# A change to a kernel

A Trainium2 kernel in Tile. Each change is traced through the code before it is run; then its result is given, and at the end why.

## The inputs

From the reference program:

~~~python
kernel_name = 'mk_seq_postln_d1_jaxref_r4_567ec6'
~~~

The reference program's inputs, by name, type and shape:

~~~text
L0_attn_x: float32 [16, 512, 256]
L0_attn_in_proj_w: float32 [1024, 256]
L0_attn_conv_w: float32 [512, 1, 4]
L0_attn_conv_b: float32 [512]
L0_attn_x_proj_w: float32 [48, 512]
L0_attn_dt_proj_w: float32 [512, 16]
L0_attn_dt_proj_b: float32 [512]
L0_attn_A_log: float32 [512, 16]
L0_attn_D: float32 [512]
L0_attn_out_proj_w: float32 [256, 512]
L0_attn_conv_b_w: float32 [512, 1, 4]
L0_attn_conv_b_b: float32 [512]
L0_attn_x_proj_b_w: float32 [48, 512]
L0_attn_dt_proj_b_w: float32 [512, 16]
L0_attn_dt_proj_b_b: float32 [512]
L0_attn_A_b_log: float32 [512, 16]
L0_attn_D_b: float32 [512]
L0_ffn_norm_g: float32 [256]
L0_ffn_norm_b: float32 [256]
L0_ffn_slot_g: float32 [256]
L0_ffn_slot_b: float32 [256]
L0_ffn_scale: float32 [1]
L0_ffn_slot_embeds: float32 [16, 64, 256]
L0_ffn_Wg: float32 [16, 256, 512]
L0_ffn_bg: float32 [16, 512]
L0_ffn_Wu: float32 [16, 256, 512]
L0_ffn_bu: float32 [16, 512]
L0_ffn_Wd: float32 [16, 512, 256]
L0_ffn_bd: float32 [16, 256]
~~~

## The kernel

This version passes the check below. Parts that the changes do not touch are left out, as marked.

~~~python
from contextlib import ExitStack
from functools import partial
import concourse.bass as bass
import concourse.tile as tile
from concourse import mybir
from concourse.masks import make_identity
from concourse._compat import with_exitstack
F32 = mybir.dt.float32
AF = mybir.ActivationFunctionType
ALU = mybir.AluOpType
AX = mybir.AxisListType
PSUM = bass.MemoryType.PSUM
DRAM = bass.MemoryType.DRAM
P = 128
L = 512
NL = L // P
DM = 256
NM = DM // P
DI = 512
ND = DI // P
NS = 16
DTR = 16
XB, XC = 32, 64
XW = XC + NS
KW = 4
NE = 16
SL = 64
NSL = NE * SL
NSC = NSL // P
FF = 512
# ... lines 31 to 36 stand in the diff
    mv = pool.tile([P, k, 2], F32, tag=f"{tag}_mv", name=f"{tag}_mv")
    rs = pool.tile([P, k], F32, tag=f"{tag}_rs", name=f"{tag}_rs")
    for i in range(k):
        nc.vector.bn_stats(st[:, i, :], src[:, i, :])
        nc.vector.bn_aggr(mv[:, i, :], st[:, i, :])
    nc.gpsimd.tensor_scalar(rs, mv[:, :, 1], EPS, None, ALU.add)
    nc.gpsimd.tensor_tensor(rs, rs, neghalf[:, :k], ALU.pow)
    return mv, rs
def seq_layers(tc, ident, neghalf, a, out):
    nc = tc.nc
    nb = a["x"].shape[0]
    with ExitStack() as ctx:
        drams = ctx.enter_context(tc.tile_pool(name="drams", bufs=1, space=DRAM))
        x1_dram = drams.tile([nb, L, DM], F32, name="x1_dram")
        x2_dram = drams.tile([nb, NM, P, L], F32, name="x2_dram")
        s_dram = drams.tile([nb, NM, P, NSL], F32, name="s_dram")
        e_dram = drams.tile([NE, nb * SL, DM], F32, name="e_dram")
        const = ctx.enter_context(tc.tile_pool(name="m_const", bufs=1))
        p1 = ctx.enter_context(tc.tile_pool(name="m_p1", bufs=1))
        p2 = ctx.enter_context(tc.tile_pool(name="m_p2", bufs=2))
        p3 = ctx.enter_context(tc.tile_pool(name="m_p3", bufs=3))
        dram = ctx.enter_context(tc.tile_pool(name="m_dram", bufs=3, space=DRAM))
        ps = ctx.enter_context(tc.tile_pool(name="m_ps", bufs=3, space=PSUM))
# ... lines 60 to 65 stand in the diff
            count[0] += 1
            if tail and count[0] % 8 >= 3:
                return tail[0].tile([P, 512], F32, tag="tps", name=name)
            return ps.tile([P, 512], F32, tag="mps", name=name)
        def load_x(b):
            xt = p2.tile([P, NL, DM], F32, tag="x", name=f"x_{b}")
# ... lines 72 to 84 stand in the diff
            return t
        side = []
        for s, m in (("f", ""), ("b", "_b")):
            w = {}
            w["cw"] = const.tile([P, ND, KW], F32, name=f"cw_{s}")
            nc.sync.dma_start(w["cw"], a[f"conv{m}_w"].rearrange("(c p) o j -> p c (o j)", p=P))
            w["cb"] = channels(a[f"conv{m}_b"], f"cb_{s}")
            w["xT"] = const.tile([P, ND, XW], F32, name=f"xpT_{s}")
            src = a[f"x_proj{m}T"].rearrange("(c p) e -> p c e", p=P)
            nc.gpsimd.memset(w["xT"], 0.0)
# ... lines 95 to 100 stand in the diff
            w["A"] = const.tile([P, ND, NS], F32, name=f"A_{s}")
            nc.sync.dma_start(w["A"], a[f"A{m}_log"].rearrange("(c p) n -> p c n", p=P))
            nc.scalar.activation(w["A"], w["A"], AF.Exp)
            nc.vector.tensor_scalar(w["A"], w["A"], -1.0, None, ALU.mult)
            w["Ah"] = const.tile([P, ND, NS], F32, name=f"Ah_{s}")
            nc.vector.tensor_scalar(w["Ah"], w["A"], 0.5, None, ALU.mult)
            d = channels(a[f"D{m}"], f"D_{s}")
            w["diagD"] = const.tile([P, ND, P], F32, name=f"diagD_{s}")
            for c in range(ND):
# ... lines 110 to 192 stand in the diff
                pz = bank(f"pz_{q}")
                nc.tensor.matmul(
# ... lines 195 to 204 stand in the diff
                if r == 0:
                    edge, o, i = slice(L - 1, L), rr[:, 0 : L - 1][:, ::-1], slice(1, L)
                    ins = [t[:, i][:, ::-1] for t in (dt, pz)]
                else:
# ... lines 209 to 243 stand in the diff
                    dt, rr, du = v[c]
                    db = p3.tile([P, 2, L], F32, tag="db", name=f"db_{q}_{c}")
                    nc.gpsimd.tensor_tensor(db, du.unsqueeze(1).to_broadcast([P, 2, L]), bs, ALU.mult)
                    hg = p3.tile([P, 2, L], F32, tag="hg", name=f"hg_{q}_{c}", bufs=4)
                    for j in range(2):
                        s = slice(n + j, n + j + 1)
                        h = ps_h.tile([P, L], F32, tag="h", name=f"h_{q}_{c}_{j}")
                        nc.scalar.activation(h, dt, AF.Exp, scale=w["A"][:, c, s])
                        th = p3.tile([P, L], F32, tag="th", name=f"th_{q}_{c}_{j}")
                        nc.scalar.activation(th, rr, AF.Tanh, bias=LN_1E12 / 2, scale=w["Ah"][:, c, s])
                        if r == 0:
                            nc.vector.tensor_tensor_scan(h, h, db[:, j, :], 0.0, ALU.mult, ALU.add)
                        else:
                            nc.vector.tensor_tensor_scan(
                                h[:, ::-1], h[:, ::-1], db[:, j, ::-1], 0.0, ALU.mult, ALU.add
# ... lines 259 to 298 stand in the diff
        def moe_setup():
            sg, sb = channels(a["slot_g"], "slot_g"), channels(a["slot_b"], "slot_b")
            scale = const.tile([P, 1], F32, name="scale")
# ... lines 302 to 348 stand in the diff
                    for c in range(ND):
                        nc.tensor.matmul(
                            po[:, i * DM : (i + 1) * DM],
                            y[:, c, lc * P : (lc + 1) * P],
                            outT[:, c, :],
# ... lines 354 to 428 stand in the diff
            for ep in range(lo, hi):
                e0 = 2 * ep
                needs += [("Wg", e0), ("Wg", e0 + 1)]
                for e in (e0, e0 + 1):
                    needs += [("Wu", e), ("Wd", e)]
            got, used = {}, [0]
            def prefetch():
                while len(got) < min(used[0] + 3, len(needs)):
                    key, e = needs[len(got)]
                    t = p2.tile([P, 4 * DM], F32, tag="W", name=f"{key}_{g}_{e}", bufs=3)
                    src = a[key][e]
                    k = src.shape[0] // P
                    t = t.rearrange("p (k f) -> p k f", k=k)
                    nc.sync.dma_start(t, src.rearrange("(k p) f -> p k f", p=P))
                    got[key, e] = t
            def load_slots(ep):
                st = p1.tile([P, NM, 2, 2 * SL], F32, tag="st", name=f"st_{g}_{ep}")
                for k in range(NM):
                    nc.sync.dma_start(
                        st[:, k, :, :],
# ... lines 449 to 460 stand in the diff
                    for fc in range(NF):
                        for k in range(NM):
                            nc.tensor.matmul(
                                pg[:, fc * P : (fc + 1) * P],
                                got["Wg", e][:, k, fc * P : (fc + 1) * P],
                                st[:, k, :, j * SL : (j + 1) * SL],
# ... lines 467 to 524 stand in the diff
                nc.sync.dma_start(
# ... lines 526 to 634 stand in the diff
    const = ctx.enter_context(tc.tile_pool(name="const", bufs=1))
    ident = const.tile([P, P], F32, name="ident")
    make_identity(nc, ident)
    neghalf = const.tile([P, NSC], F32, name="neghalf")
    nc.gpsimd.memset(neghalf, -0.5)
    seq_layers(tc, ident, neghalf, a, out)
_ATTN = [
    "x", "conv_w", "conv_b", "dt_proj_b", "A_log", "D",
# ... lines 643 to 645 left out
_FFN = [
    "norm_g", "norm_b", "slot_g", "slot_b", "scale", "slot_embeds", "Wg", "bg", "Wu", "bu", "Wd", "bd",
]
def kernel(**inputs):
    import numpy as _np
    import concourse.bacc as _bacc
    from concourse.bass_utils import run_bass_kernel_spmd as _run
# ... lines 653 to 656 left out
    arrays, args = {}, {}
# ... lines 658 to 660 left out
        args[name] = nc.dram_tensor(
            f"in_{name}_dram", v.shape, mybir.dt.from_np(v.dtype), kind="ExternalInput"
        ).ap()
    shape = given["x"].shape
# ... lines 665 to 669 left out
~~~

## The check

Each version is built for the chip and then run in the instruction-level simulator with its race detector on. The run must end, and the outputs must be finite and agree with the reference within bounds. A version can fail by a data race, a semaphore race, a deadlock, NaN or inf, wrong values, a read of memory that it has not written, or a refusal by the build. The simulator fills memory that was never written with NaN and refuses most reads of bytes that still belong to an earlier tile. Tile gives a tile its slot at its first write; tiles of one tag take their slots in the order in which the code first writes them, while other ready work may be reordered; a deadlock over slots is found when the kernel is built. The race detector takes semaphore waits and drains, with what follows from them, as order. Queue order serves between TensorE's matmuls and transposes, except in the row-tile case below; on another engine it does not order a compute instruction's write after an earlier compute instruction's read, whatever the distance. It also counts as data races, when nothing orders them, two engines on one PSUM bank and 32-partition quadrant, reads included; two matmuls from different row tiles of one tiling mode into one bank and quadrant; and two Pool instructions in which different Q7 cores both read or both write the same 16 partitions, the cores being counted from each operand's start partition. A wait on an engine's compute instruction covers its earlier compute instructions. Most reads of SBUF or PSUM bytes last written under another tensor's name are refused, padding included.

## Change 1, to the kernel above

~~~diff
--- before.py
+++ after.py
@@ -31,6 +31,7 @@
 NF = FF // P
 EPS = 1e-5
 LN_1E12 = 27.631021115928547
+HOLD = -1
 def row_stats(nc, pool, src, neghalf, tag):
     k = src.shape[1]
     st = pool.tile([P, k, 6], F32, tag=f"{tag}_st", name=f"{tag}_st")
@@ -60,6 +61,7 @@
         scan_psum = ctx.enter_context(ExitStack())
         ps_acc = scan_psum.enter_context(tc.tile_pool(name="m_acc", bufs=2, space=PSUM))
         ps_h = scan_psum.enter_context(tc.tile_pool(name="m_h", bufs=3, space=PSUM))
+        BANKS = 3
         tail = []
         count = [0]
         def bank(name):
@@ -72,13 +74,9 @@
             nc.sync.dma_start(xt, a["x"][b].rearrange("(c p) d -> p c d", p=P))
             return xt
         xs = {0: load_x(0)}
-        inT = const.tile([P, NM, 2 * DI], F32, name="inT")
-        nc.sync.dma_start(inT, a["in_projT"].rearrange("(k p) e -> p k e", p=P))
         outT = const.tile([P, ND, DM], F32, name="outT")
         unit = const.tile([XW, 1], F32, name="unit")
         nc.vector.tensor_copy(unit, ident[:XW, DTR : DTR + 1])
-        halfI = const.tile([P, P], F32, name="halfI")
-        nc.vector.tensor_scalar(halfI, ident, 0.5, None, ALU.mult)
         def channels(src, name):
             t = const.tile([P, src.shape[0] // P], F32, name=name)
             nc.sync.dma_start(t, src.rearrange("(c p) -> p c", p=P))
@@ -95,6 +93,7 @@
             nc.sync.dma_start(w["xT"][:, :, :DTR], src[:, :, :DTR])
             nc.sync.dma_start(w["xT"][:, :, XB : XB + NS], src[:, :, DTR : DTR + NS])
             nc.sync.dma_start(w["xT"][:, :, XC:XW], src[:, :, DTR + NS :])
+            nc.vector.tensor_scalar(w["xT"][:, :, XC:XW], w["xT"][:, :, XC:XW], 0.5, None, ALU.mult)
             w["dtT"] = const.tile([DTR + 1, DI], F32, name=f"dtT_{s}")
             nc.sync.dma_start(w["dtT"][:DTR, :], a[f"dt_proj{m}T"])
             nc.sync.dma_start(w["dtT"][DTR : DTR + 1, :], a[f"dt_proj{m}_b"].unsqueeze(0))
@@ -110,83 +109,97 @@
                 nc.vector.tensor_scalar(w["diagD"][:, c, :], ident, d[:, c : c + 1], None, ALU.mult)
             side.append(w)
         nc.sync.dma_start(outT, a["out_projT"].rearrange("(c p) o -> p c o", p=P))
+        def late(ins):
+            return tc.keep_in_program_order(ins)
         def taps(dst, src, w, c, last):
-            nc.scalar.activation(dst, src, AF.Identity, scale=w["cw"][:, c, KW - 1 : KW])
+            late(
+                nc.scalar.activation(
+                    dst, src, AF.Identity, bias=w["cb"][:, c : c + 1], scale=w["cw"][:, c, KW - 1 : KW]
+                )
+            )
             for j in range(1, KW):
                 o = last if j == KW - 1 else dst
-                nc.vector.scalar_tensor_tensor(
+                ins = nc.vector.scalar_tensor_tensor(
                     o[:, j:], src[:, : L - j], w["cw"][:, c, KW - 1 - j : KW - j], dst[:, j:], ALU.mult, ALU.add
                 )
+                if j == 1:
+                    late(ins)
         def project(xT, e, name):
+            wt = p3.tile([P, NM, P], F32, tag="inw", name=f"w_{name}")
+            nc.sync.dma_start(wt, a["in_projT"].rearrange("(k p) e -> p k e", p=P)[:, :, e * P : (e + 1) * P])
             pp = bank(name)
             for k in range(NM):
-                nc.tensor.matmul(
-                    pp, inT[:, k, e * P : (e + 1) * P], xT[:, k, :], start=(k == 0), stop=(k == NM - 1)
-                )
+                nc.tensor.matmul(pp, wt[:, k, :], xT[:, k, :], start=(k == 0), stop=(k == NM - 1))
             return pp
-        def prep_forward(b, out):
+        def prep_forward(b, lo, hi, out):
             xt = xs[b]
-            xT = p1.tile([P, NM, L], F32, tag="xT", name=f"xT_{b}")
-            for k in range(NM):
-                pt = bank(f"ptx_{b}_{k}")
-                for lc in range(NL):
-                    nc.tensor.transpose(
-                        pt[:, lc * P : (lc + 1) * P], xt[:, lc, k * P : (k + 1) * P], ident
-                    )
-                nc.scalar.copy(xT[:, k, :], pt)
-                yield
-            xf = p1.tile([P, ND, L], F32, tag="xf", name=f"xf_{b}")
-            for c in range(ND):
+            if lo == 0:
+                out["xT"] = p1.tile([P, NM, L], F32, tag="xT", name=f"xT_{b}")
+                for k in range(NM):
+                    yield 1
+                    pt = bank(f"ptx_{b}_{k}")
+                    for lc in range(NL):
+                        nc.tensor.transpose(
+                            pt[:, lc * P : (lc + 1) * P], xt[:, lc, k * P : (k + 1) * P], ident
+                        )
+                    yield HOLD
+                    late(nc.scalar.copy(out["xT"][:, k, :], pt))
+                out["u"] = p1.tile([P, ND, L], F32, tag="xf", name=f"xf_{b}")
+            xT, xf = out["xT"], out["u"]
+            for c in range(lo, hi):
+                yield 1
                 pp = project(xT, c, f"pin_{b}_{c}")
+                yield HOLD
                 taps(xf[:, c, :], pp, side[0], c, xf[:, c, :])
-                yield
-            for c in range(ND):
-                nc.scalar.activation(xf[:, c, :], xf[:, c, :], AF.Silu, bias=side[0]["cb"][:, c : c + 1])
-            yield
-            out.update(xT=xT, u=xf)
-            yield from project_unit(b, 0, out)
+            if hi == ND:
+                yield 0
+                late(nc.scalar.activation(xf, xf, AF.Silu))
+                yield from project_unit(b, 0, out)
         def turn_back(b, fwd, out):
             xb = p1.tile([P, ND, L], F32, tag="xb", name=f"xb_{b}")
             for c in range(ND):
+                yield 1
                 pb = bank(f"pb_{b}_{c}")
                 taps(pb, fwd["u"][:, c, :], side[1], c, xb[:, c, :])
                 nc.scalar.copy(xb[:, c, 0 : KW - 1], pb[:, 0 : KW - 1])
-                yield
             out["u"] = xb
         def prep_backward(b, fwd, out):
             xb = out["u"]
             res = p1.tile([P, ND, L], F32, tag="res", name=f"res_{b}")
             for c in range(ND):
-                nc.scalar.activation(
-                    xb[:, c, :], xb[:, c, :], AF.Silu, bias=side[1]["cb"][:, c : c + 1]
-                )
-            for c in range(ND):
+                yield 1
                 pp = project(fwd["xT"], ND + c, f"pres_{b}_{c}")
-                nc.scalar.activation(res[:, c, :], pp, AF.Silu)
-            yield
+                yield HOLD
+                late(nc.scalar.copy(res[:, c, :], pp))
+            yield 0
+            late(nc.scalar.activation(xb, xb, AF.Silu))
+            with tc.high_priority():
+                nc.scalar.activation(res, res, AF.Silu)
             out["res"] = res
             yield from project_unit(b, 1, out)
         def project_unit(b, r, out):
             w = side[r]
             q = f"{b}_{r}"
+            yield 1
             px = bank(f"px_{q}")
             for c in range(ND):
                 nc.tensor.matmul(
                     px[:XW, :], w["xT"][:, c, :], out["u"][:, c, :], start=(c == 0), stop=(c == ND - 1)
                 )
-            xd = p1.tile([XW, L], F32, tag="xd", name=f"xd_{q}")
+            yield HOLD
+            xd = p1.tile([XW, L], F32, tag=f"xd_{r}", name=f"xd_{q}")
             bc = dram.tile([2, NS, L], F32, tag="bc", name=f"bc_{q}")
             if r == 0:
-                nc.scalar.activation(xd, px[:XW, :], AF.Identity, bias=unit)
+                late(nc.scalar.activation(xd, px[:XW, :], AF.Identity, bias=unit))
             else:
-                nc.scalar.activation(xd[: XB + NS, :], px[: XB + NS, :], AF.Identity, bias=unit[: XB + NS])
+                late(nc.scalar.activation(xd[: XB + NS, :], px[: XB + NS, :], AF.Identity, bias=unit[: XB + NS]))
                 nc.scalar.copy(xd[XC:XW, :], px[XC:XW, ::-1])
             nc.sync.dma_start(bc[0], xd[XB : XB + NS, :])
             nc.sync.dma_start(bc[1], xd[XC:XW, :])
             out.update(xd=xd, bc=bc)
-            yield
         def prep_pair(b, r, p, v):
             w = side[r]
+            yield 2
             pzs = []
             for c in (2 * p, 2 * p + 1):
                 q = f"{b}_{r}_{c}"
@@ -195,10 +208,17 @@
                     pz, w["dtT"][:, c * P : (c + 1) * P], v["xd"][: DTR + 1, :], start=True, stop=True
                 )
                 pzs.append((c, q, pz))
+            yield HOLD
             dts = {}
             for c, q, pz in pzs:
                 dts[c] = dt = p2.tile([P, L], F32, tag="dt", name=f"dt_{q}", bufs=4)
-                nc.scalar.activation(dt, pz, AF.Softplus)
+                if len(dts) == 1:
+                    act = nc.scalar.activation(dt, pz, AF.Softplus)
+                    late(act)
+                else:
+                    with tc.high_priority():
+                        nc.scalar.activation(dt, pz, AF.Softplus)
+            yield HOLD
             for c, q, pz in pzs:
                 dt = dts[c]
                 rr = p2.tile([P, L], F32, tag="rr", name=f"rr_{q}", bufs=4)
@@ -209,35 +229,38 @@
                     edge, o, i = slice(0, 1), rr[:, 1:L], slice(0, L - 1)
                     ins = [t[:, i] for t in (dt, pz)]
                 nc.gpsimd.memset(rr[:, edge], 0.0)
-                nc.vector.tensor_tensor_scan(o, ins[0], ins[1], 0.0, ALU.add, ALU.max)
+                late(nc.vector.tensor_tensor_scan(o, ins[0], ins[1], 0.0, ALU.add, ALU.max))
                 du = p2.tile([P, L], F32, tag="du", name=f"du_{q}", bufs=4)
                 nc.gpsimd.tensor_tensor(du, dt, v["u"][:, c, :], ALU.mult)
                 v[c] = (dt, rr, du)
-            yield
         pending = []
         evictions = []
         def add_up(depth):
             while len(pending) > depth:
-                first, last, c, hc, accs, w, u, extra, name = pending.pop(0)
+                first, unit, last, c, hc, accs, w, u, name, done = pending.pop(0)
                 if first:
                     accs[c] = ps_acc.tile([P, L], F32, tag="acc", name=name)
                 for j in range(2):
-                    nc.tensor.matmul(
-                        accs[c], halfI, hc[:, j, :], start=(first and j == 0), stop=(last and j == 1)
-                    )
-                if first:
+                    late(
+                        nc.tensor.matmul(
+                            accs[c], ident, hc[:, j, :], start=(first and j == 0), stop=(last and j == 1)
+                        )
+                    )
+                if unit:
                     nc.tensor.matmul(accs[c], w["diagD"][:, c, :], u[:, c, :], start=False, stop=False)
-                    if extra is not None:
-                        nc.tensor.matmul(accs[c], ident, extra[:, c, :], start=False, stop=False)
+                if last:
+                    evictions.append(partial(done, c))
         def evict():
             while evictions:
                 evictions.pop(0)()
-        def scan_pair(b, r, p, v, accs, extra, beside):
+        def scan_part(b, r, p, v, accs, done, then):
+            prep.drain()
+            prep.gens += [[1, g] for g in then]
             w = side[r]
             for n in range(0, NS, 2):
                 q = f"{b}_{r}_{p}_{n}"
                 bs = p3.tile([P, 2, L], F32, tag="bs", name=f"bs_{q}")
-                cs = p3.tile([P, 2, L], F32, tag="cs", name=f"cs_{q}")
+                cs = p3.tile([P, 2, L], F32, tag="cs", name=f"cs_{q}", bufs=2)
                 for t, rows in ((bs, v["bc"][0, n : n + 2, :]), (cs, v["bc"][1, n : n + 2, :])):
                     nc.sync.dma_start(t, rows.unsqueeze(0).to_broadcast([P, 2, L]))
                 for c in (2 * p, 2 * p + 1):
@@ -259,40 +282,62 @@
                             )
                         nc.vector.scalar_tensor_tensor(hg[:, j, :], th, 1.0, h, ALU.add, ALU.mult)
                     nc.gpsimd.tensor_tensor(hg, hg, cs, ALU.mult)
-                    pending.append((n == 0, n == NS - 2, c, hg, accs, w, v["u"], extra, f"acc_{q}_{c}"))
-                    add_up(1)
+                    pending.append(
+                        (r == n == 0, n == 0, r == 1 and n == NS - 2, c, hg, accs, w, v["u"], f"acc_{q}_{c}", done)
+                    )
                     evict()
-                    while beside:
-                        if next(beside[0], "end") != "end":
-                            break
-                        beside.pop(0)
-                    work.step()
-            for g in beside:
-                for _ in g:
-                    pass
-        class Work:
+                    beside_scan()
+                    add_up(2)
+        class Side:
             def __init__(self):
-                self.gens, self.left, self.credit = [], 0, 0.0
-            def add(self, steps, gen, first=False):
-                self.gens.insert(0 if first else len(self.gens), [steps, gen])
+                self.gens, self.hold, self.need, self.left, self.credit = [], None, 0, 0, 0.0
+            def add(self, steps, gen):
+                self.gens.append([steps, gen])
             def begin(self, scan_steps):
-                self.left = scan_steps
-            def step(self):
-                self.credit += sum(n for n, _ in self.gens) / max(self.left, 1)
+                self.left, self.credit = scan_steps, 0.0
+            def go(self):
+                at = count[0]
+                mark = next(self.gens[0][1], None)
+                if mark == HOLD:
+                    self.hold = at if self.hold is None else self.hold
+                    return
+                self.hold, self.need = None, mark or 0
+                if mark is None:
+                    self.gens.pop(0)
+            def take_up(self):
+                if self.hold is not None:
+                    self.go()
+            def piece(self):
+                while self.gens and self.hold is None:
+                    oldest = min([x.hold for x in sides if x.hold is not None], default=count[0])
+                    if count[0] - oldest + self.need > BANKS:
+                        return
+                    head = self.gens[0]
+                    head[0] = max(head[0] - 1, 1)
+                    fresh = len(head) == 2
+                    if fresh:
+                        head.append(True)
+                    self.go()
+                    if not fresh and (not self.gens or self.gens[0] is head):
+                        return
+            def paced_piece(self):
+                self.credit = min(self.credit + sum(x[0] for x in self.gens) / max(self.left, 1), 2.0)
                 self.left -= 1
-                while self.credit >= 1.0 and self.gens:
+                if self.credit >= 1.0 and self.gens and self.hold is None:
                     self.credit -= 1.0
-                    self.one()
-            def one(self):
-                head = self.gens[0]
-                if next(head[1], "end") == "end":
-                    self.gens.pop(0)
-                else:
-                    head[0] = max(head[0] - 1, 1)
+                    self.piece()
             def drain(self):
                 while self.gens:
-                    self.one()
-        work = Work()
+                    for x in sides:
+                        x.take_up()
+                    self.piece()
+        prep, front, back = sides = [Side(), Side(), Side()]
+        def beside_scan():
+            for x in sides:
+                x.take_up()
+            prep.piece()
+            back.paced_piece()
+            front.paced_piece()
         seT = const.tile([P, NM, NSL], F32, name="seT")
         gain, shift = channels(a["norm_g"], "norm_g"), channels(a["norm_b"], "norm_b")
         biases = {}
@@ -302,47 +347,51 @@
             nc.sync.dma_start(scale, a["scale"].unsqueeze(0).to_broadcast([P, 1]))
             for t in (sg, sb):
                 nc.vector.tensor_scalar(t, t, scale, None, ALU.mult)
-            se = p1.tile([P, NSC, DM], F32, tag="big", name="se")
+            se = p1.tile([P, NSC, DM], F32, tag="ceo", name="se")
             nc.sync.dma_start(se, a["slot_embeds"].rearrange("e (s) d -> (e s) d").rearrange("(c p) d -> p c d", p=P))
-            yield
+            yield 0
             mv, rs = row_stats(nc, p1, se, neghalf, "se")
-            yield
-            scaled(se, se, mv, rs, "se")
-            yield
+            sh = shifts(mv, rs, "se")
+            yield 0
+            scaled(se, se, sh, rs)
             for k in range(NM):
                 for h in range(NSC // 4):
+                    yield 1
                     pt = bank(f"pse_{k}_{h}")
                     for j in range(4):
                         nc.tensor.transpose(
                             pt[:, j * P : (j + 1) * P], se[:, h * 4 + j, k * P : (k + 1) * P], ident
                         )
+                    yield HOLD
                     nc.scalar.activation(
                         seT[:, k, h * 512 : (h + 1) * 512], pt, AF.Identity, bias=sb[:, k : k + 1], scale=sg[:, k : k + 1]
                     )
-                    yield
             for key in ("bg", "bu"):
                 rows = p1.tile([NE * NF, P], F32, tag="et", name=f"{key}_rows", bufs=2)
                 nc.sync.dma_start(rows, a[key].rearrange("e (c p) -> (e c) p", p=P))
+                yield 1
                 pt = bank(f"{key}_ps")
                 nc.tensor.transpose(pt[:, : NE * NF], rows, ident[: NE * NF, : NE * NF])
+                yield HOLD
                 t = const.tile([P, NE * NF], F32, name=f"{key}_cols")
                 nc.scalar.copy(t, pt[:, : NE * NF])
                 biases[key] = t
-                yield
-        def scaled(dst, src, mv, rs, tag):
-            k = src.shape[1]
-            sh = p2.tile([P, k], F32, tag=f"{tag}_sh", name=f"{tag}_sh")
+        def shifts(mv, rs, tag):
+            sh = p2.tile([P, mv.shape[1]], F32, tag=f"{tag}_sh", name=f"{tag}_sh")
             nc.gpsimd.tensor_tensor(sh, mv[:, :, 0], rs, ALU.mult)
             nc.gpsimd.tensor_scalar(sh, sh, -1.0, None, ALU.mult)
-            for i in range(k):
-                nc.scalar.activation(
+            return sh
+        def scaled(dst, src, sh, rs):
+            for i in range(src.shape[1]):
+                ins = nc.scalar.activation(
                     dst[:, i, :], src[:, i, :], AF.Identity, bias=sh[:, i : i + 1], scale=rs[:, i : i + 1]
                 )
+                if i == 0:
+                    late(ins)
         def finish(b, y):
-            yield
-            yield
             xt = xs.pop(b)
             for h in range(NL // 2):
+                yield 1
                 po = bank(f"po_{b}_{h}")
                 for i in range(2):
                     lc = 2 * h + i
@@ -354,75 +403,96 @@
                             start=(c == 0),
                             stop=(c == ND - 1),
                         )
+                yield HOLD
                 x2 = xt[:, 2 * h : 2 * h + 2, :].rearrange("p c d -> p (c d)")
-                nc.vector.tensor_tensor(x2, x2, po, ALU.add)
-                yield
+                late(nc.vector.tensor_tensor(x2, x2, po, ALU.add))
             mv, rs = row_stats(nc, p2, xt, neghalf, "m1")
-            yield
-            scaled(xt, xt, mv, rs, "m1")
-            nc.scalar.dma_start(x1_dram[b].rearrange("(c p) d -> p c d", p=P), xt)
+            sh = shifts(mv, rs, "m1")
             r2 = p2.tile([P, NL], F32, tag="m1_r2", name=f"m1_r2_{b}")
             nc.gpsimd.tensor_tensor(r2, mv[:, :, 1], rs, ALU.mult)
             nc.gpsimd.tensor_tensor(r2, r2, rs, ALU.mult)
             nc.gpsimd.tensor_scalar(r2, r2, EPS, None, ALU.add)
             nc.gpsimd.tensor_tensor(r2, r2, neghalf[:, :NL], ALU.pow)
-            yield
-            xn = p1.tile([P, NL, DM], F32, tag="tok", name=f"xn_{b}")
+            yield 0
+            scaled(xt, xt, sh, rs)
+            nc.scalar.dma_start(x1_dram[b].rearrange("(c p) d -> p c d", p=P), xt)
+            yield 0
+            xn = p1.tile([P, NL, DM], F32, tag="xn", name=f"xn_{b}")
             for i in range(NL):
-                nc.scalar.activation(xn[:, i, :], xt[:, i, :], AF.Identity, scale=r2[:, i : i + 1])
-            yield
+                ins = nc.scalar.activation(xn[:, i, :], xt[:, i, :], AF.Identity, scale=r2[:, i : i + 1])
+                if i == 0:
+                    late(ins)
             x2T = p1.tile([P, NM, L], F32, tag="x2T", name=f"x2T_{b}")
             for k in range(NM):
+                yield 1
                 pt = bank(f"px2_{b}_{k}")
                 for lc in range(NL):
                     nc.tensor.transpose(
                         pt[:, lc * P : (lc + 1) * P], xn[:, lc, k * P : (k + 1) * P], ident
                     )
-                nc.scalar.activation(
-                    x2T[:, k, :], pt, AF.Identity, bias=shift[:, k : k + 1], scale=gain[:, k : k + 1]
-                )
-                yield
+                yield HOLD
+                late(
+                    nc.scalar.activation(
+                        x2T[:, k, :], pt, AF.Identity, bias=shift[:, k : k + 1], scale=gain[:, k : k + 1]
+                    )
+                )
             nc.scalar.dma_start(x2_dram[b].rearrange("k p l -> p k l"), x2T)
             yield from dispatch(b, xn, x2T)
         def dispatch(b, xn, x2T):
             for sc in range(NSC):
                 i = f"{b}_{sc}"
+                yield 1
                 pl = bank(f"pl_{i}")
                 for k in range(NM):
                     nc.tensor.matmul(
                         pl, seT[:, k, sc * P : (sc + 1) * P], x2T[:, k, :], start=(k == 0), stop=(k == NM - 1)
                     )
+                yield HOLD
                 nm = p3.tile([P, 1], F32, tag="nm", name=f"nm_{i}")
-                nc.vector.reduce_max(nm, pl, AX.X, negate=True)
+                late(nc.vector.reduce_max(nm, pl, AX.X, negate=True))
                 et = p1.tile([P, L], F32, tag="et", name=f"et_{i}", bufs=2)
                 sm = p3.tile([P, 1], F32, tag="sm", name=f"sm_{i}")
                 nc.scalar.activation(et, pl, AF.Exp, bias=nm, accum_out=sm)
                 nc.vector.reciprocal(sm, sm)
                 nc.scalar.activation(et, et, AF.Identity, scale=sm)
-                yield
+                yield 1
                 pt = bank(f"pd_{i}")
                 for lc in range(NL):
                     nc.tensor.transpose(pt[:, lc * P : (lc + 1) * P], et[:, lc * P : (lc + 1) * P], ident)
-                if sc % 4 == 0:
-                    dis = p1.tile([P, NL, 512], F32, tag="big", name=f"dis_{i}")
-                nc.scalar.copy(
-                    dis[:, :, (sc % 4) * P : (sc % 4 + 1) * P], pt.rearrange("p (l s) -> p l s", s=P)
-                )
-                yield
-                if sc % 4 == 3:
-                    h = sc // 4
+                yield HOLD
+                if sc % 2 == 0:
+                    dis = p1.tile([P, NL, 256], F32, tag="dis", name=f"dis_{i}")
+                late(
+                    nc.scalar.copy(
+                        dis[:, :, (sc % 2) * P : (sc % 2 + 1) * P], pt.rearrange("p (l s) -> p l s", s=P)
+                    )
+                )
+                if sc % 2 == 1:
+                    yield 1
+                    h = sc // 2
+                    pq = bank(f"pq_{i}")
                     for k in range(NM):
-                        pq = bank(f"pq_{i}_{k}")
                         for lc in range(NL):
                             nc.tensor.matmul(
-                                pq, xn[:, lc, k * P : (k + 1) * P], dis[:, lc, :], start=(lc == 0), stop=(lc == NL - 1)
+                                pq[:, k * 256 : (k + 1) * 256],
+                                xn[:, lc, k * P : (k + 1) * P],
+                                dis[:, lc, :],
+                                start=(lc == 0),
+                                stop=(lc == NL - 1),
                             )
-                        sl = p1.tile([P, 512], F32, tag="sl", name=f"sl_{i}_{k}")
-                        nc.scalar.activation(
-                            sl, pq, AF.Identity, bias=shift[:, k : k + 1], scale=gain[:, k : k + 1]
+                    yield HOLD
+                    sl = p1.tile([P, NM, 256], F32, tag="sl", name=f"sl_{i}")
+                    for k in range(NM):
+                        ins = nc.scalar.activation(
+                            sl[:, k, :],
+                            pq[:, k * 256 : (k + 1) * 256],
+                            AF.Identity,
+                            bias=shift[:, k : k + 1],
+                            scale=gain[:, k : k + 1],
                         )
-                        nc.scalar.dma_start(s_dram[b, k, :, h * 512 : (h + 1) * 512], sl)
-                        yield
+                        if k == 0:
+                            late(ins)
+                    nc.scalar.dma_start(s_dram[b, :, :, h * 256 : (h + 1) * 256].rearrange("k p s -> p k s"), sl)
         def experts(g, lo, hi):
             b0, rows = 2 * g, 2 * SL
             needs = []
@@ -449,12 +519,54 @@
                         s_dram[b0 : b0 + 2, k, :, ep * 2 * SL : (ep + 1) * 2 * SL].rearrange("b p s -> p b s"),
                     )
                 return st
+            prefetch()
+            st = load_slots(lo)
+            yield 0
+            eos = []
+            def take_out():
+                e, po, bd = eos.pop(0)
+                eo = p2.tile([P, DM], F32, tag="eo", name=f"eo_{g}_{e}", bufs=1)
+                late(nc.vector.tensor_tensor(eo, po[:, :DM], bd, ALU.add))
+                nc.sync.dma_start(e_dram[e, b0 * SL : (b0 + 2) * SL, :], eo)
+            def up(e, j, st):
+                pu = bank(f"pu_{g}_{e}")
+                for fc in range(NF):
+                    for k in range(NM):
+                        nc.tensor.matmul(
+                            pu[:, fc * P : (fc + 1) * P],
+                            got["Wu", e][:, k, fc * P : (fc + 1) * P],
+                            st[:, k, :, j * SL : (j + 1) * SL],
+                            start=(k == 0),
+                            stop=(k == NM - 1),
+                        )
+                used[0] += 1
+                return pu
+            def times(e, ht, pu):
+                for fc in range(NF):
+                    ins = nc.vector.scalar_tensor_tensor(
+                        ht[:, fc, :],
+                        pu[:, fc * P : (fc + 1) * P],
+                        biases["bu"][:, e * NF + fc : e * NF + fc + 1],
+                        ht[:, fc, :],
+                        ALU.add,
+                        ALU.mult,
+                    )
+                    if fc == 0:
+                        late(ins)
+            def down(e, ht):
+                bd = p2.tile([P, DM], F32, tag="bd", name=f"bd_{g}_{e}", bufs=1)
+                nc.sync.dma_start(bd, a["bd"][e : e + 1, :].to_broadcast([P, DM]))
+                po = bank(f"peo_{g}_{e}")
+                for fc in range(NF):
+                    nc.tensor.matmul(
+                        po[:, :DM], ht[:, fc, :], got["Wd", e][:, fc, :], start=(fc == 0), stop=(fc == NF - 1)
+                    )
+                used[0] += 1
+                eos.append((e, po, bd))
             for ep in range(lo, hi):
                 e0 = 2 * ep
-                prefetch()
-                st = load_slots(ep)
-                yield
-                hts = []
+                yield 2
+                pgs = []
                 for j in range(2):
                     e = e0 + j
                     pg = bank(f"pg_{g}_{e}")
@@ -467,58 +579,38 @@
                                 start=(k == 0),
                                 stop=(k == NM - 1),
                             )
-                    hts.append((e, j, pg))
+                    pgs.append(pg)
                 used[0] += 2
-                for i, (e, j, pg) in enumerate(hts):
+                yield HOLD
+                prefetch()
+                hts = []
+                for j, pg in enumerate(pgs):
+                    e = e0 + j
                     ht = p2.tile([P, NF, rows], F32, tag="ht", name=f"ht_{g}_{e}")
                     for fc in range(NF):
-                        nc.scalar.activation(
-                            ht[:, fc, :],
-                            pg[:, fc * P : (fc + 1) * P],
-                            AF.Gelu,
-                            bias=biases["bg"][:, e * NF + fc : e * NF + fc + 1],
-                        )
-                    hts[i] = (e, j, ht)
-                prefetch()
-                yield
-                for e, j, ht in hts:
-                    bd = p2.tile([P, DM], F32, tag="bd", name=f"bd_{g}_{e}")
-                    nc.sync.dma_start(bd, a["bd"][e : e + 1, :].to_broadcast([P, DM]))
-                    pu = bank(f"pu_{g}_{e}")
-                    for fc in range(NF):
-                        for k in range(NM):
-                            nc.tensor.matmul(
-                                pu[:, fc * P : (fc + 1) * P],
-                                got["Wu", e][:, k, fc * P : (fc + 1) * P],
-                                st[:, k, :, j * SL : (j + 1) * SL],
-                                start=(k == 0),
-                                stop=(k == NM - 1),
-                            )
-                    for fc in range(NF):
-                        nc.vector.scalar_tensor_tensor(
-                            ht[:, fc, :],
-                            pu[:, fc * P : (fc + 1) * P],
-                            biases["bu"][:, e * NF + fc : e * NF + fc + 1],
-                            ht[:, fc, :],
-                            ALU.add,
-                            ALU.mult,
-                        )
-                    used[0] += 1
+                        args = (ht[:, fc, :], pg[:, fc * P : (fc + 1) * P], AF.Gelu)
+                        col = biases["bg"][:, e * NF + fc : e * NF + fc + 1]
+                        if j == fc == 0:
+                            late(nc.scalar.activation(*args, bias=col))
+                        else:
+                            with tc.high_priority():
+                                nc.scalar.activation(*args, bias=col)
+                    hts.append(ht)
+                for j in range(2):
+                    yield 1
+                    pu = up(e0 + j, j, st)
+                    if j == 1 and ep + 1 < hi:
+                        st = load_slots(ep + 1)
+                    yield HOLD
                     prefetch()
-                    yield
-                    po = bank(f"peo_{g}_{e}")
-                    for fc in range(NF):
-                        nc.tensor.matmul(
-                            po[:, :DM], ht[:, fc, :], got["Wd", e][:, fc, :], start=(fc == 0), stop=(fc == NF - 1)
-                        )
-                    eo = p2.tile([P, DM], F32, tag="eo", name=f"eo_{g}_{e}")
-                    nc.vector.tensor_tensor(eo, po[:, :DM], bd, ALU.add)
-                    nc.sync.dma_start(e_dram[e, b0 * SL : (b0 + 2) * SL, :], eo)
-                    used[0] += 1
+                    times(e0 + j, hts[j], pu)
+                    yield 1
+                    down(e0 + j, hts[j])
+                    yield HOLD
                     prefetch()
-                    yield
+                    take_out()
         def combine(b):
-            eo = p1.tile([P, NSC, DM + 1], F32, tag="big", name=f"ceo_{b}")
+            eo = p1.tile([P, NSC, DM + 1], F32, tag="ceo", name=f"ceo_{b}")
             nc.gpsimd.memset(eo[:, :, DM : DM + 1], 1.0)
             own = e_dram[:, b * SL : (b + 1) * SL, :]
             for j in range(2):
@@ -526,109 +618,121 @@
                     eo[j * SL : (j + 1) * SL, :, :DM],
                     own.rearrange("(c j) s o -> j s c o", j=2)[j],
                 )
-            x1 = p1.tile([P, NL, DM], F32, tag="tok", name=f"cx1_{b}")
+            x1 = p1.tile([P, NL, DM], F32, tag="cx1", name=f"cx1_{b}")
             nc.sync.dma_start(x1, x1_dram[b].rearrange("(c p) d -> p c d", p=P))
-            x2T = p1.tile([P, NM, L], F32, tag="x2T", name=f"cx2T_{b}")
-            nc.sync.dma_start(x2T, x2_dram[b].rearrange("k p l -> p k l"))
-            yield
-            yield
+            def load_x2(lc):
+                t = p2.tile([P, NM, P], F32, tag="cx2", name=f"cx2_{b}_{lc}")
+                nc.sync.dma_start(t, x2_dram[b, :, :, lc * P : (lc + 1) * P].rearrange("k p l -> p k l"))
+                return t
+            x2 = load_x2(0)
+            yield 0
+            prev = []
+            def take_in():
+                lc, po = prev.pop()
+                sm = p3.tile([P, 1], F32, tag="csm", name=f"csm_{b}_{lc}")
+                late(nc.vector.reciprocal(sm, po[:, DM : DM + 1]))
+                nc.vector.scalar_tensor_tensor(
+                    x1[:, lc, :], po[:, :DM], sm, x1[:, lc, :], ALU.mult, ALU.add
+                )
             for lc in range(NL):
                 i = f"{b}_{lc}"
+                yield 2
                 cls = []
-                nm = p3.tile([P, 3], F32, tag="cnm", name=f"cnm_{i}")
                 for h in range(2):
                     cl = bank(f"cl_{i}_{h}")
                     for k in range(NM):
                         nc.tensor.matmul(
                             cl,
-                            x2T[:, k, lc * P : (lc + 1) * P],
+                            x2[:, k, :],
                             seT[:, k, h * 512 : (h + 1) * 512],
                             start=(k == 0),
                             stop=(k == NM - 1),
                         )
-                    nc.vector.reduce_max(nm[:, h : h + 1], cl, AX.X)
                     cls.append(cl)
+                if lc + 1 < NL:
+                    x2 = load_x2(lc + 1)
+                yield HOLD
+                nm = p3.tile([P, 3], F32, tag="cnm", name=f"cnm_{i}")
+                late(nc.vector.reduce_max(nm[:, 0:1], cls[0], AX.X))
+                nc.vector.reduce_max(nm[:, 1:2], cls[1], AX.X)
                 nc.vector.reduce_max(nm[:, 2:3], nm[:, 0:2], AX.X, negate=True)
-                sm = p3.tile([P, 1], F32, tag="csm", name=f"csm_{i}")
                 cm = p1.tile([P, NSL], F32, tag="cm", name=f"cm_{i}")
                 for h in range(2):
                     nc.scalar.activation(cm[:, h * 512 : (h + 1) * 512], cls[h], AF.Exp, bias=nm[:, 2:3])
-                yield
-                ct = p1.tile([P, NSC, P], F32, tag="ct", name=f"ct_{i}")
+                yield 2
+                pts = []
                 for h in range(NSC // 4):
                     pt = bank(f"ctp_{i}_{h}")
                     for j in range(4):
                         sc = h * 4 + j
                         nc.tensor.transpose(pt[:, j * P : (j + 1) * P], cm[:, sc * P : (sc + 1) * P], ident)
-                    nc.scalar.copy(ct[:, 4 * h : 4 * h + 4, :], pt.rearrange("p (c n) -> p c n", n=P))
-                yield
+                    pts.append(pt)
+                yield HOLD
+                ct = p1.tile([P, NSC, P], F32, tag="ct", name=f"ct_{i}")
+                for h, pt in enumerate(pts):
+                    ins = nc.scalar.copy(ct[:, 4 * h : 4 * h + 4, :], pt.rearrange("p (c n) -> p c n", n=P))
+                    if h == 0:
+                        late(ins)
+                yield 1
                 po = bank(f"cpo_{i}")
                 for sc in range(NSC):
                     nc.tensor.matmul(
                         po[:, : DM + 1], ct[:, sc, :], eo[:, sc, :], start=(sc == 0), stop=(sc == NSC - 1)
                     )
-                nc.vector.reciprocal(sm, po[:, DM : DM + 1])
-                nc.vector.scalar_tensor_tensor(
-                    x1[:, lc, :], po[:, :DM], sm, x1[:, lc, :], ALU.mult, ALU.add
-                )
-                yield
+                prev.append((lc, po))
+                yield HOLD
+                take_in()
             mv, rs = row_stats(nc, p2, x1, neghalf, "c1")
-            yield
-            scaled(x1, x1, mv, rs, "c1")
+            sh = shifts(mv, rs, "c1")
+            yield 0
+            scaled(x1, x1, sh, rs)
             nc.scalar.dma_start(out[b].rearrange("(c p) d -> p c d", p=P), x1)
-            yield
-        def run(*gens):
-            for g in gens:
-                for _ in g:
-                    pass
-        FINISH, COMBINE, PAIR = 31, 16, 6
+        FINISH, COMBINE, PAIR = 26, 13, 5
         fwd = {}
-        run(prep_forward(0, fwd), prep_pair(0, 0, 0, fwd))
-        work.add(9, moe_setup())
+        for gen in (prep_forward(0, 0, ND, fwd), prep_pair(0, 0, 0, fwd)):
+            prep.add(1, gen)
+        prep.drain()
+        front.add(8, moe_setup())
         for b in range(nb):
             bwd, nxt, accs = {}, {}, {}
-            if b >= 2 and b % 2 == 0:
-                work.add(3 * PAIR, experts(b // 2 - 1, 0, 3))
-                if b >= 4:
-                    work.add(COMBINE, combine(b - 3))
-            if b >= 2 and b % 2 == 1:
-                work.add(5 * PAIR, experts(b // 2 - 1, 3, 8))
-                work.add(COMBINE, combine(b - 3))
-            work.begin(64)
-            yf = fwd["u"]
-            def keep(c, accs=accs, yf=yf):
-                nc.scalar.copy(yf[:, c, :], accs[c])
-            def gate(c, accs=accs, bwd=bwd):
+            if b >= 3 and b % 2 == 1:
+                g = (b - 3) // 2
+                back.add(8 * PAIR, experts(g, 0, 8))
+                back.add(COMBINE, combine(2 * g))
+                back.add(COMBINE, combine(2 * g + 1))
+            front.begin(64)
+            back.begin(128 if b % 2 == 1 and b + 1 < nb else 64)
+            def gate(c, b=b, accs=accs, bwd=bwd):
                 y = bwd["res"]
-                nc.vector.tensor_tensor(y[:, c, :], y[:, c, :], accs[c], ALU.mult)
-            def done(b=b, bwd=bwd):
-                work.add(FINISH, finish(b, bwd["res"]), first=True)
-            for p in range(2):
-                scan_pair(
-                    b, 0, p, fwd, accs, None,
-                    [turn_back(b, fwd, bwd), prep_pair(b, 0, 1, fwd)] if p == 0 else [prep_backward(b, fwd, bwd), prep_pair(b, 1, 0, bwd)],
-                )
-                evictions += [partial(keep, c) for c in (2 * p, 2 * p + 1)]
+                late(nc.vector.tensor_tensor(y[:, c, :], y[:, c, :], accs[c], ALU.mult))
+                if c == ND - 1:
+                    front.add(FINISH, finish(b, y))
+            scan_part(
+                b, 0, 0, fwd, accs, None, [turn_back(b, fwd, bwd), prep_backward(b, fwd, bwd), prep_pair(b, 1, 0, bwd)]
+            )
+            scan_part(b, 1, 0, bwd, accs, gate, [prep_pair(b, 0, 1, fwd)])
+            then = [prep_pair(b, 1, 1, bwd)]
             if b + 1 < nb:
                 xs[b + 1] = load_x(b + 1)
-            for p in range(2):
-                beside = [prep_pair(b, 1, 1, bwd)]
-                if p == 1:
-                    beside = [prep_forward(b + 1, nxt), prep_pair(b + 1, 0, 0, nxt)] if b + 1 < nb else []
-                scan_pair(b, 1, p, bwd, accs, yf, beside)
-                evictions += [partial(gate, c) for c in (2 * p, 2 * p + 1)]
-            evictions.append(done)
+                then.append(prep_forward(b + 1, 0, 2, nxt))
+            scan_part(b, 0, 1, fwd, accs, None, then)
+            then = [prep_forward(b + 1, 2, ND, nxt), prep_pair(b + 1, 0, 0, nxt)] if b + 1 < nb else []
+            scan_part(b, 1, 1, bwd, accs, gate, then)
+            front.drain()
+            if b % 2 == 0:
+                back.drain()
             fwd = nxt
         add_up(0)
         evict()
         scan_psum.close()
         tail.append(ctx.enter_context(tc.tile_pool(name="t_ps", bufs=5, space=PSUM)))
-        if nb >= 4:
-            work.add(COMBINE, combine(nb - 3))
-        work.add(8 * PAIR, experts(nb // 2 - 1, 0, 8))
-        work.add(COMBINE, combine(nb - 2))
-        work.add(COMBINE, combine(nb - 1))
-        work.drain()
+        BANKS = 8
+        back.drain()
+        front.drain()
+        g = nb // 2 - 1
+        for gen in (experts(g, 0, 8), combine(2 * g), combine(2 * g + 1)):
+            back.add(1, gen)
+        back.drain()
 @with_exitstack
 def seq_postln_kernel(ctx: ExitStack, tc: tile.TileContext, a, out):
     nc = tc.nc
~~~

### Trace

1. The diff, hunk by hunk.
- `HOLD = -1` and `BANKS = 3` are new.
- `inT` and `halfI` go. Weights stream through p3 tag `inw`, and columns XC:XW of `xT` are halved.
- `taps` takes the conv bias. `late` wraps instructions in `tc.keep_in_program_order`.
- `prep_forward` is split by `lo, hi`. `turn_back`, `prep_backward`, `project_unit` and `prep_pair` yield bank counts or HOLD. `xd` becomes `xd_0`/`xd_1`.
- `add_up` keeps one accumulator per channel chunk over both directions, with depth 2. `keep` and `extra` go.
- `Work` is replaced by three `Side` objects, `prep`, `front` and `back`, sharing tag `mps` (3 banks).
- `moe_setup`, `finish`, `dispatch`, `experts` and `combine` get HOLD points and new tags: `xn`, `dis`, `ceo`, `cx1`, `cx2`.
- The main loop now runs parts (0,0), (1,0), (0,1), (1,1), and `prep_backward` moves into the first part.

2. The halving. `hg` is `(th+1)*h` times `cs`, formerly summed through `halfI`. Now `w["xT"][:, :, XC:XW]` is scaled by 0.5 after its DMA, so C arrives halved and the matmul uses `ident`. The product is linear in C, and the `unit` bias touches row 16 only. The values agree.

3. The conv bias. Before, Silu added `cb` after all taps. Now the first Identity carries `bias=w["cb"]`, and the later taps add to `dst`. Columns 0..2 of `xb` are copied from `pb`, which also holds the bias. Same sum, so one Silu over all of `xf` is right.

4. The accumulators. `first` is `r == n == 0`, so chunk c starts in part (0,p) and stops in part (1,p). The `diagD` matmul is added at each n == 0 with that side's `u`. Does m_acc (2 bufs) suffice? Items 14 and 15 of part (1,0) pop at steps 0 and 1 of part (0,1). Their gates are emitted by `evict()` at steps 1 and 2, and the accumulator of chunk 2 is first written by `add_up(2)` at step 2. Its predecessor's gate is already in the code, so this closes. PSUM pools total 3 + 2 + 3 = 8 banks.

5. Tag `xf` (one slot). Is `xf_{b+1}` written before the last read of `xf_b`? In part (0,1), `prep_pair(b,1,1)` occupies steps 0 to 2, the two `ptx` transposes run at steps 2 and 3, `pin_0` at step 4, and the first `taps` write at step 5. The `diagD` matmuls for chunks 2 and 3 pop at steps 2 and 3, and `du` was made earlier. The write comes after the reads, so `xf` closes.

6. Tag `res` (`p1`, bufs=1). The last reads of `res_b` are the gates and, in `finish`, `y[:, c, lc * P : (lc + 1) * P]`. The write of the next one is `late(nc.scalar.copy(res[:, c, :], pp))` in `prep_backward`, now in the first part of the next sequence. Which comes first in the code? Take sequence 0 followed by sequence 1. After `front.drain()` and `back.drain()` both are empty, and `front.begin(64)` sets left 64, credit 0. `scan_part(1,0,0)` starts with two items pending.
- Step 0: `prep.piece` starts `turn_back` (fresh, yields 1) and goes again, doing chunk 0. `add_up(2)` pops chunk 2's last item.
- Step 1: gate(2); `turn_back` chunk 1; chunk 3's last item pops.
- Step 2: gate(3) runs `front.add(FINISH, finish(b, y))`. `turn_back` chunk 2. Front credit is 26/62 = 0.42.
- Step 3: chunk 3 ends `turn_back`. The head changed, so `piece` goes on into `prep_backward` and emits the `pres_0` matmuls, then HOLD. Credit 0.85.
- Step 4: `take_up` emits the copy into `res_1[:, 0]`, the first write of the new `res`; `piece` emits `pres_1`. Front credit 1.28, less 1: `finish(0)` starts and emits `po_0`. The bank test is 1 + 1 > 3, false.
- Step 5: copy of `res_1[:, 1]`; the DVE add consumes `po_0`; `pres_2`. Credit 0.28 + 24/59 = 0.69.
- Step 6: copy of `res_1[:, 2]`; `pres_3`; credit 0.69 + 24/58 = 1.10, so `po_1` is emitted.
The first write of `res_1` therefore precedes, in the code, both groups of reads of `res_0`.

7. Can reordering save it? `res` has one slot, and a tile is released only after all its accessors, the `po_1` matmuls among them. So every copy into `res_1` waits for `po_1`. Tag `mps` gives banks at first write, in code order: `pres_0`, `pres_1`, `po_0`, `pres_2`, `pres_3`, `po_1`. The earlier `pb` banks have readers independent of `res_1` and come free. `pres_0` and `pres_1` take two banks, and `po_0` takes the third. `po_0` is freed by its DVE add, and `pres_2` takes that bank. Now all three hold `pres` tiles whose only reader is a copy waiting for the `res` slot. `pres_3` and `po_1` need a fourth bank.

8. The cycle: `po_1` waits for a bank; the banks wait for the copies into `res_1`; the copies wait for the release of `res_0`; that release waits for `po_1`. It does not depend on what `keep_in_program_order` does exactly, because tag order and slot counts alone close it. Does the `BANKS` test prevent it? It counts only banks under HOLD. `take_up` clears `prep.hold` once the copy is emitted, although that copy cannot run. It does not help.

9. Did the old code have this? There `prep_backward` ran beside the second scan pair, at least 16 steps later, and `finish` was added with `first=True`. The old order put the `po` groups well before the new `res` write.

10. Remaining places. `xb_1` is first written after the last `diagD` read of `xb_0`, popped in part (1,1) at steps 2 and 3. `xT` is last read in `prep_backward`, drained before part (1,0). In `dispatch`, `dis` is filled over two `sc` (256 columns) and `pq` uses two 256-column halves of one bank, the groups one after the other. `experts` for group 0 starts at b = 3, after `front.drain()` at b = 2 has emitted `finish(1)`, so its `s_dram` reads have writers. `Side.drain` takes up every hold before each piece, so the Python loop itself ends. New ScalarE and VectorE operands in PSUM are F32, and the Pool operands stay in SBUF.

11. Weighing. Arithmetic and accumulators close. The single `res` slot together with three `mps` banks forms a cycle at the start of sequence 1, whenever there are at least two sequences, as `nb // 2` and the expert groups presuppose. It is met on every schedule, since slots of a tag follow code order, and it should be found while the kernel is built. The forecast is a deadlock over slots. What remains uncertain is the behaviour of the unseen builder method.

Verdict before the run: it deadlocks (chance of passing: 8 in 100).

### Result

The version deadlocked.

~~~text
DeadlockException: Deadlock detected!
Tile x_2_2663 (needed by I-2664, InstDMACopy from kernel.py::74) is waiting for a slot of tag 'x' of pool 'm_p2' (bufs=2); all of that tag's slots are held by x_0_94, x_1_1025.
Tile Wd_0_0_5453 (needed by I-5454, InstDMACopy from kernel.py::512) is waiting for a slot of tag 'W' of pool 'm_p2' (bufs=3); all of that tag's slots are held by Wg_0_0_5340, Wg_0_1_5342, Wu_0_0_5344.
Tile bd_0_1_5745 (needed by I-5746, InstDMACopy from kernel.py::558) is waiting for a slot of tag 'bd' of pool 'm_p2' (bufs=1); all of that tag's slots are held by bd_0_0_5601.
Tile ceo_1_9152 (needed by I-9153, InstMemset from kernel.py::614) is waiting for a slot of tag 'ceo' of pool 'm_p1' (bufs=1); all of that tag's slots are held by ceo_0_8335.
Tile rr_1_0_2_2342 (needed by I-2343, InstMemset from kernel.py::231) is waiting for a slot of tag 'rr' of pool 'm_p2' (bufs=4); all of that tag's slots are held by rr_1_0_0_1602, rr_1_0_1_1607, rr_1_1_0_2163, rr_1_1_1_2168.
Tile res_1_1909 (needed by I-1939, InstTensorCopy from kernel.py::173) is waiting for a slot of tag 'res' of pool 'm_p1' (bufs=1); all of that tag's slots are held by res_0_337.
Tile w_pin_2_2_3121 (needed by I-3122, InstDMACopy from kernel.py::129) is waiting for a slot of tag 'inw' of pool 'm_p3' (bufs=3); all of that tag's slots are held by w_pin_2_0_2827, w_pin_2_1_2854, w_pres_1_3_2002.
Tile pres_1_3_2004 (needed by I-2005, InstMatmult from kernel.py::132) is waiting for a slot of tag 'mps' of pool 'm_ps' (bufs=3); all of that tag's slots are held by pres_1_0_1912, pres_1_1_1942, pres_1_2_1976.
Tile hg_1_0_0_8_0_2067 (needed by I-2073, InstTensorScalarPtr from kernel.py::283) is waiting for a slot of tag 'hg' of pool 'm_p3' (bufs=4); all of that tag's slots are held by hg_1_0_0_4_0_1925, hg_1_0_0_4_1_1958, hg_1_0_0_6_0_1987, hg_1_0_0_6_1_2020.
[cut]
~~~

## Trying a fix

Steps 6 to 8 found it: `res_1` waits while `res_0` holds the one `res` slot, and `pres_1_3` waits for `mps`, held by `pres_1_0`, `pres_1_1`, `pres_1_2`. The output projection must precede `prep_backward`. Queueing it there spares a second 8 KiB slot.

~~~diff
--- before.py
+++ after.py
@@ -389,5 +389,5 @@
                 if i == 0:
                     late(ins)
-        def finish(b, y):
+        def project_out(b, y):
             xt = xs.pop(b)
             for h in range(NL // 2):
@@ -407,4 +407,6 @@
                 x2 = xt[:, 2 * h : 2 * h + 2, :].rearrange("p c d -> p (c d)")
                 late(nc.vector.tensor_tensor(x2, x2, po, ALU.add))
+            front.add(FINISH, finish(b, xt))
+        def finish(b, xt):
             mv, rs = row_stats(nc, p2, xt, neghalf, "m1")
             sh = shifts(mv, rs, "m1")
@@ -688,5 +690,5 @@
             scaled(x1, x1, sh, rs)
             nc.scalar.dma_start(out[b].rearrange("(c p) d -> p c d", p=P), x1)
-        FINISH, COMBINE, PAIR = 26, 13, 5
+        FINISH, COMBINE, PAIR = 24, 13, 5
         fwd = {}
         for gen in (prep_forward(0, 0, ND, fwd), prep_pair(0, 0, 0, fwd)):
@@ -707,5 +709,5 @@
                 late(nc.vector.tensor_tensor(y[:, c, :], y[:, c, :], accs[c], ALU.mult))
                 if c == ND - 1:
-                    front.add(FINISH, finish(b, y))
+                    prep.gens.insert(1, [1, project_out(b, y)])
             scan_part(
                 b, 0, 0, fwd, accs, None, [turn_back(b, fwd, bwd), prep_backward(b, fwd, bwd), prep_pair(b, 1, 0, bwd)]
@@ -725,4 +727,5 @@
         add_up(0)
         evict()
+        prep.drain()
         scan_psum.close()
         tail.append(ctx.enter_context(tc.tile_pool(name="t_ps", bufs=5, space=PSUM)))
~~~

At step 2 `turn_back` is still the head of `prep`, so `project_out` lands before `prep_backward`. Both `po` groups then precede the first copy into the new `res`, and the last sequence is served by the added `prep.drain()`. The normalisation stays on `front` and ends its use of `x` well before the next load. The remaining risk is a fault hidden behind the deadlock. Chance of passing: 77 in 100.

The patched version passed the check.

The run confirms that the build completes and the check's outputs agree once both `po` groups precede `prep_backward`; the patched version was not run on a chip. The patch cures the fault. It gives up pacing of the output projection through `front` and starts `prep_backward` about two scan steps later. Neither the change of `FINISH` to 24 nor the added `prep.drain()` was tested alone. The word "must" in the try is too strong: by the slot counts alone, a second slot for `res` would also break this cycle, since the copies into `res_1` would no longer wait for `res_0`, though its 8 KiB per partition would not fit in the about 208 KiB of SBUF beside the tiles already there. That was not tried.

## Why change 1 failed

The deciding rule, from the check's text, is that tiles of one tag are first written in the order in which the code writes them. With one slot for `res`, the last reader of the old tile has to get its `mps` bank before copies that wait for that slot tie up every bank. Before the change, `prep_backward` ran beside the second scan pair, and `finish` was put first in the queue, so the `po` groups came first.

On a chip. The build stops while the instructions are being ordered, so no program exists and nothing reaches a chip.

The trace in hindsight. The forecast of a deadlock was right. Steps 6 to 8 decided it, and the credits recount as 0.42, 0.85, 1.28, 0.69 and 1.10. One clause in step 8 is false: "It counts only banks under HOLD". The test takes `count[0] - oldest` plus `need`, where `oldest` is the count just before the piece that opened the oldest open hold, so it also counts later banks that are under no hold; the sum at `po_1` is still 1 + 1, so the finding stands. The result settles the doubt in step 11 about the unseen builder method: the cycle stands with it in place. Step 9's account of the old protection agrees with the printed removed lines. The patched version leaves the `BANKS` test as it was and passes, so changing the order of the groups was enough.

To carry over. When a change moves a tile's first write earlier, or moves later the last readers of the tile whose slot it takes, count by hand, through the pacing credits, whether those readers are still emitted first. If they are not, ask whether they need a slot of another tag, such as a shared PSUM bank, that work waiting for the new tile can hold entirely.
